# A change to a kernel

A Trainium2 kernel in raw Bass. Each change is traced through the code before it is run; then its result is given, and at the end why.

## The inputs

From the reference program:

~~~python
kernel_name = 'mk_vit_tower_d1_tok_img1024_r4_d382f7'
~~~

The reference program's inputs, by name, type and shape:

~~~text
x: float32 [16, 3, 96, 96]
L0_tok_W: float32 [256, 768]
L0_tok_b: float32 [256]
L0_attn_ln1_w: float32 [256]
L0_attn_ln1_b: float32 [256]
L0_attn_ln2_w: float32 [256]
L0_attn_ln2_b: float32 [256]
L0_attn_att_tmk: float32 [1, 1, 256]
L0_attn_att_tmv: float32 [1, 1, 256]
L0_attn_att_tmr: float32 [1, 1, 256]
L0_attn_time_decay: float32 [256]
L0_attn_time_first: float32 [256]
L0_attn_Wk: float32 [256, 256]
L0_attn_Wv: float32 [256, 256]
L0_attn_Wr: float32 [256, 256]
L0_attn_Wo: float32 [256, 256]
L0_attn_ffn_tmk: float32 [1, 1, 256]
L0_attn_ffn_tmr: float32 [1, 1, 256]
L0_attn_Wkey: float32 [1024, 256]
L0_attn_Wrec: float32 [256, 256]
L0_attn_Wval: float32 [256, 1024]
L0_ffn_w_gate: float32 [768, 256]
L0_ffn_w_up: float32 [768, 256]
L0_ffn_w_down: float32 [256, 768]
~~~

## The kernel

This version passes the check below. Parts that the changes do not touch are left out, as marked.

~~~python
import concourse.bass as bass
from concourse import mybir
from contextlib import ExitStack
P = 128
D = 256
FB = D // P
IMGS, TOK = 16, 36
NT = IMGS * TOK
# ... lines 9 to 19 stand in the diff
TP = TOK + 1
HK = 1024 // P
FF = 768
FK = FF // P
# ... lines 24 to 30 left out
LN_EPS = 1e-5
# ... lines 32 to 40 left out
def build(nc, patches_d, vecs_d, wtok_d, wk_d, wv_d, wr_d, wo_d, wrec_d, wkey_d, wval_d, wgate_d, wup_d,
# ... lines 42 to 48 left out
    with ctx:
        def sb(name, *shape, dtype=fp32):
            return ctx.enter_context(nc.sbuf_tensor(name, list(shape), dtype))
        def sem(name):
            return ctx.enter_context(nc.semaphore(name))
        front = sb("front", P, PK * (NT + D))
        patches = front[:, 0:PK * NT].rearrange("p (c k t) -> p c k t", c=CH, k=PK)
        wtok = front[:, PK * NT:PK * (NT + D)].rearrange("p (k n) -> p k n", k=PK)
        hidden = front[:, 0:HK * NT].rearrange("p (k t) -> p k t", t=NT)
        vecs = sb("vecs", P, len(VECS), FB)
        wk, wv, wr, wo, wrec = (sb(n, P, FB, D) for n in ("wk", "wv", "wr", "wo", "wrec"))
        wkey = sb("wkey", P, FB, HK * P)
        wval = sb("wval", P, HK, D)
        ffn_raw = sb("ffn_raw", P, 3, FF * D // P)
# ... lines 63 to 76 left out
        wo_mean = sb("wo_mean", P, FB, P)
# ... lines 78 to 89 left out
        dm, xk, xv, xr, tmp = (sb(n, P, CH, FB, CT) for n in ("dm", "xk", "xv", "xr", "tmp"))
# ... lines 91 to 104 left out
        den = plain(10)
        ea = plain(11)
        num = plain(5)
# ... lines 108 to 118 left out
        gate_f, sig_f = rows(xk), rows(xv)
        up_f, silu_f = ((rows(tmp)[:, 0, :], rows(tmp)[:, 1, :], rows(dm)[:, 0, :]),
                        (rows(xr)[:, 0, :], rows(xr)[:, 1, :], rows(dm)[:, 1, :]))
# ... lines 122 to 133 left out
        ps = ctx.enter_context(nc.psum_tensor("ps", [P, 8, 512], fp32))
        names = (["in_patch0_%d" % j for j in range(PIECES)] + ["in_wtok%d" % j for j in range(PIECES)]
                 + ["in_patch1"] + ["in_" + n for n in (
            "vecs", "wk", "wv", "wr", "wo", "wrec", "wkey", "wval", "ffn0", "ffn1", "ffn2")] + ["stored"])
        dma = {n: sem(n) for n in names}
        zeroed, const_ready, ident_ready = sem("zeroed"), sem("const_ready"), sem("ident_ready")
        wneg_ready, wseg_ready, floor_ready = sem("wneg_ready"), sem("wseg_ready"), sem("floor_ready")
        wo_sum_ready, wo_shift_ready = sem("wo_sum_ready"), sem("wo_shift_ready")
        wo_mean_ready, wo_ready = sem("wo_mean_ready"), sem("wo_ready")
        omean_done, omean_ready, h3_ready = sem("omean_done"), sem("omean_ready"), sem("h3_ready")
        bmax_ready, bscale_ready, binv_ready = sem("bmax_ready"), sem("bscale_ready"), sem("binv_ready")
        wround_ready, wq_ready = sem("wround_ready"), sem("wq_ready")
        wrow_ready, wrinv_ready, brel_ready = sem("wrow_ready"), sem("wrinv_ready"), sem("brel_ready")
        wt_done, wt_hi_ready, wt_lo_ready = sem("wt_done"), sem("wt_hi_ready"), sem("wt_lo_ready")
        (tok_done, mean_done, var_done, k_done, v_done, r_done, o_done, rec_done, key_done, val_done) = (
            sem(n) for n in ("tok_done", "mean_done", "var_done", "k_done", "v_done", "r_done", "o_done",
                             "rec_done", "key_done", "val_done"))
        gate_done, up_done, down_done = sem("gate_done"), sem("up_done"), sem("down_done")
        h_ready, dev_ready, sq_ready, ln_ready, rstd_ready = (
            sem(n) for n in ("h_ready", "dev_ready", "sq_ready", "ln_ready", "rstd_ready"))
        h_dve_ready, dev_half_ready, sq_half_ready, fold_ready = (
            sem(n) for n in ("h_dve_ready", "dev_half_ready", "sq_half_ready", "fold_ready"))
        norm_ready, x0_ready, hn_ready, dm_ready, mix_ready = (
            sem(n) for n in ("norm_ready", "x0_ready", "hn_ready", "dm_ready", "mix_ready"))
        kp_ready, v_ready, abs_ready, ea_ready, soft_ready, logsig_ready, sig_r_ready = (
            sem(n) for n in ("kp_ready", "v_ready", "abs_ready", "ea_ready", "soft_ready", "logsig_ready",
                             "sig_r_ready"))
        pp_ready, first_ready, arg0_ready, arg1_ready, diff_ready, exp01_ready, gain_ready = (
            sem(n) for n in ("pp_ready", "first_ready", "arg0_ready", "arg1_ready", "diff_ready", "exp01_ready",
# ... lines 163 to 170 stand in the diff
        mx_ready, mx1_ready, mxb_done, top_ready, scale_step, fac_ready, scale_ready = (
            sem(n) for n in ("mx_ready", "mx1_ready", "mxb_done", "top_ready", "scale_step",
                             "fac_ready", "scale_ready"))
        gate_f_ready, sig_f_ready, up_f_ready, silu_f_ready, silu_pool_ready, prod_pool_ready = (
            sem(n) for n in ("gate_f_ready", "sig_f_ready", "up_f_ready", "silu_f_ready", "silu_pool_ready",
                             "prod_pool_ready"))
        mxup_ready, mxsilu_ready = sem("mxup_ready"), sem("mxsilu_ready")
        xq_ready, xhi_ready, xlo_ready = sem("xq_ready"), sem("xhi_ready"), sem("xlo_ready")
        gate_ready, up_ready = sem("gate_ready"), sem("up_ready")
        gq_ready, sig_ready, sigq_ready, silu_ready = (
            sem(n) for n in ("gq_ready", "sig_ready", "sigq_ready", "silu_ready"))
        gq0_ready, uq_pool_ready, up_f5_ready, tq_pool_ready, tq0_ready, oq0_ready = (
            sem(n) for n in ("gq0_ready", "uq_pool_ready", "up_f5_ready", "tq_pool_ready", "tq0_ready",
                             "oq0_ready"))
        tq_ready, uq_ready, prod_ready, oq_ready, ohi_ready, olo_ready, out_sc_ready, out_ready = (
            sem(n) for n in ("tq_ready", "uq_ready", "prod_ready", "oq_ready", "ohi_ready", "olo_ready",
                             "out_sc_ready", "out_ready"))
        def cols(t, c):
            return t[:, c, :, :]
        def imgs(t, c, b=None):
            if b is None:
                return t[:, c, :, :].rearrange("p b (i t) -> p (b i) t", t=TOK)
            return t[:, c, b, :].rearrange("p (i t) -> p i t", t=TOK)
        def now(t, c, b=None):
            return t[:, c, :, 1:TP] if b is None else t[:, c, b * CI:(b + 1) * CI, 1:TP]
        def before(t, c, b=None):
            return t[:, c, :, 0:TOK] if b is None else t[:, c, b * CI:(b + 1) * CI, 0:TOK]
        def run(t, c):
            return t[:, c, :, :].rearrange("p i t -> p (i t)")
        def bank(n, count=1):
            return ps[:, n, 0:CT] if count == 1 else ps[:, n:n + count, 0:CT]
        def twice(ap):
            return ap.unsqueeze(1).to_broadcast([P, FB, CT])
        TOKB, MEAN1, VAR1 = (0, 2), (4, 6), (6, 7)
        KB, VB, RB = (0, 6), (2, 0), (4, 2)
# ... lines 206 to 212 stand in the diff
        MXB = 6
        block = ctx.enter_context(nc.Block())
# ... lines 215 to 228 stand in the diff
            sp.dma_start(wval[:, :, :], wval_d).then_inc(dma["in_wval"], 16)
            for i, w in ((1, wup_d), (2, wdown_d)):
                sp.dma_start(ffn_raw[:, i, :], w).then_inc(dma["in_ffn%d" % i], 16)
            for c in range(CH):
                for m in range(FB):
                    sp.wait_ge(out_ready, FB * c + m + 1)
                    sp.dma_start(out_d[:, m, c * CT:(c + 1) * CT], x0[:, c, m, :])\
                        .then_inc(dma["stored"], 16)
            sp.wait_ge(dma["stored"], 16 * CH * FB)
        @block.gpsimd
        def _(pool):
# ... lines 240 to 252 left out
            def to_int(dst, src, i, m, ready):
                pool.wait_ge(fac_ready, i + 1)
                pool.tensor_scalar(dst[:, m, :], src[:, m, :], fac[:, i:i + 1], 0.0, ALU.mult, ALU.add)\
                    .then_inc(ready, 1)
            for m in range(FK + 1):
                if 1 <= m < FK:
                    to_int(gate_q, gate, 1, m, gq_ready)
                if m:
                    pool.wait_ge(sig_ready, m)
                    pool.tensor_scalar(sig_q[:, m - 1, :], sig[:, m - 1, :], 65536.0, 0.0, ALU.mult, ALU.add)\
                        .then_inc(sigq_ready, 1)
            for j, m in enumerate(POOLED):
                pool.wait_ge(gate_f_ready, j + 1)
                pool.wait_ge(sig_f_ready, j + 1)
                pool.tensor_tensor(sig[:, m, :], sig_f[:, j, :], gate_f[:, j, :], ALU.mult)\
# ... lines 268 to 271 left out
            for j, m in enumerate(POOLED2):
                pool.wait_ge(silu_f_ready, j + 1)
                if m == 5:
                    pool.wait_ge(up_f5_ready, 1)
                else:
                    pool.wait_ge(up_f_ready, j + 1)
# ... lines 278 to 283 stand in the diff
            act.activation(wneg[:, :], decay, ACT.Exp).then_inc(wneg_ready, 1)
            act.wait_ge(const_ready, 3)
            def embed(c, b):
                act.wait_ge(tok_done, FB * c + b + 1)
                act.activation(h[:, c, b, :], bank(TOKB[c] + b), ACT.Identity,
                               bias=tok_b[:, b:b + 1]).then_inc(h_ready, 1)
            def square(n, c):
                if (n, c) in HALVED:
                    act.wait_ge(dev_half_ready, HALVED.index((n, c)) + 1)
                    act.activation(sq[:, c, 0, :], dev[:, c, 0, :], ACT.Square).then_inc(sq_half_ready, 1)
                    act.wait_ge(dev_ready, CH * n + c + 1)
                    act.activation(sq[:, c, 1, :], dev[:, c, 1, :], ACT.Square).then_inc(sq_ready, 1)
                else:
                    act.wait_ge(dev_ready, CH * n + c + 1)
                    act.activation(cols(sq, c), cols(dev, c), ACT.Square).then_inc(sq_ready, 1)
            def rstd(n, c):
                act.wait_ge(var_done, CH * n + c + 1)
                t = lnr[:, c, 0, :]
                act.activation(t, bank(VAR[n][c]), ACT.Ln, bias=eps1[:, :]).then_inc(ln_ready, 1)
                if n == 0:
                    act.activation(lnr[:, c, 1, :], bank(VAR[n][c]), ACT.Ln, bias=eps2[:, :],
                                   scale=1.0 + LN_EPS).then_inc(ln_ready, 1)
                    t = lnr[:, c, :, :]
                    act.wait_ge(ln_ready, 2 * (c + 1))
                else:
                    act.wait_ge(ln_ready, 2 * CH + CH * (n - 1) + c + 1)
                act.activation(t, t, ACT.Exp, scale=-0.5).then_inc(rstd_ready, 1)
            def key_out(c):
                act.wait_ge(k_done, c + 1)
                act.activation(kp[:, c, :, 1:TP].rearrange("p (b i) t -> p b i t", b=FB),
                               bank(KB[c], 2).rearrange("p b (i t) -> p b i t", t=TOK), ACT.Copy).then_inc(kp_ready, 1)
            def value_out(c):
                act.wait_ge(v_done, c + 1)
                act.activation(cols(v, c), bank(VB[c], 2), ACT.Copy).then_inc(v_ready, 1)
            def centre_out():
                act.wait_ge(wo_shift_ready, 1)
                for k in range(FB):
                    act.activation(wo_mean[:, k, :], mean_w[:, :], ACT.Copy, scale=wo_sum[:, k:k + 1])\
                        .then_inc(wo_mean_ready, 1)
                    act.activation(wo[:, k, :], wo[:, k, :], ACT.Identity, bias=wo_shift[:, k:k + 1])\
                        .then_inc(wo_ready, 1)
            def out_mean(c):
                act.wait_ge(omean_done, c + 1)
                act.activation(lnr[:, c, 1, :], bank(OMB[c]), ACT.Copy).then_inc(omean_ready, 1)
            def soft_abs(n, c):
                if n == 0:
# ... lines 330 to 342 stand in the diff
                act.activation(cols(ea, c), cols(ea, c), ACT.Exp).then_inc(sig_r_ready, 1)
            def exps01(c):
                act.wait_ge(arg0_ready, FB * (c + 1))
                act.wait_ge(arg1_ready, c + 1)
                act.activation(now(ex01, c), now(ex01, c), ACT.Exp).then_inc(exp01_ready, 1)
# ... lines 348 to 358 stand in the diff
                    act.wait_ge(wt_done, g + 1)
                    act.activation(flat[:, g * 512:(g + 1) * 512], ps[:, WTB[g], :], ACT.Copy)\
                        .then_inc(wt_hi_ready, 1)
            def relu(c, m):
# ... lines 363 to 365 left out
                act.activation(hidden[:, m, c * CT:(c + 1) * CT], bank(KEYB[m % 2]), ACT.Relu)\
# ... lines 367 to 375 left out
            embed(1, 1)
            centre_out()
            key_out(0)
            square(0, 1)
# ... lines 380 to 402 stand in the diff
            relu(0, 2)
            square_hidden(0, 0)
            square_hidden(0, 1)
            relu(0, 3)
# ... lines 407 to 413 stand in the diff
            square_hidden(0, 5)
            square_hidden(0, 6)
            relu(0, 7)
# ... lines 417 to 425 stand in the diff
            relu(1, 1)
            square_hidden(1, 0)
            relu(1, 2)
            square_hidden(1, 1)
# ... lines 430 to 436 stand in the diff
            relu(1, 6)
            relu(1, 7)
            square_hidden(1, 4)
            square_hidden(1, 5)
            square_hidden(1, 6)
            sigmoid_out(1, 1)
# ... lines 443 to 445 left out
            square(2, 1)
            weights_out(1, 3)
            rstd(2, 1)
            weights_out(3, 6)
# ... lines 450 to 455 stand in the diff
                    act.activation(dst[:, m, c * CT:(c + 1) * CT], bank(TILEB[(CH * m + c) % 6]), ACT.Copy,
                                   scale=wrow[:, i, m:m + 1]).then_inc(ready, 1)
            def to_int(dst, src, i, m, ready):
                act.activation(dst[:, m, :], src[:, m, :], ACT.Copy, scale=fac[:, i:i + 1]).then_inc(ready, 1)
# ... lines 460 to 465 left out
            for m in range(FK):
# ... lines 467 to 470 left out
                act.activation(sig[:, m, :], gate_q[:, m, :], ACT.Sigmoid, scale=sc[:, 1:2])\
# ... lines 472 to 496 left out
        def _(dve):
            def block_maxima(i):
                dve.wait_ge(dma["in_ffn%d" % i], 16)
                w3 = ffn_raw[:, i, :].rearrange("p (n q) -> p n q", q=QB)
                dve.tensor_reduce(bmax[:, i, :], w3, AX.X, ALU.max, apply_absolute_value=True)\
                    .then_inc(bmax_ready, 1)
            def block_scales(i):
                dve.wait_ge(bmax_ready, i + 1)
                dve.tensor_scalar(bmax[:, i, :], bmax[:, i, :], 1.0 / 7.0, TINY, ALU.mult, ALU.max)\
# ... lines 506 to 508 left out
            def round_weights(i):
                w3 = ffn_raw[:, i, :].rearrange("p (n q) -> p n q", q=QB)
# ... lines 511 to 514 left out
                dve.tensor_tensor(q3, w3, binv[:, i, :].unsqueeze(2).to_broadcast([P, NQB, QB]),
                                  ALU.mult).then_inc(wround_ready, 1)
            def row_scales(i):
# ... lines 518 to 524 left out
                dve.scalar_tensor_tensor(s3, s3, WTOP, wrinv[:, i, 0:blocks].unsqueeze(2)
                                         .to_broadcast([P, blocks, NQB // blocks]), ALU.mult, ALU.mult)\
                    .then_inc(brel_ready, 1)
                dve.tensor_scalar(wrow[:, i, 0:blocks], wrow[:, i, 0:blocks], 1.0 / WTOP, None, ALU.mult)\
                    .then_inc(wrow_ready, 1)
            def rescale(i):
                w3 = ffn_raw[:, i, :].rearrange("p (n q) -> p n q", q=QB)
# ... lines 532 to 534 left out
                dve.tensor_tensor(w3, q3, bmax[:, i, :].unsqueeze(2).to_broadcast([P, NQB, QB]),
                                  ALU.mult).then_inc(wq_ready, 1)
            def weights_low(g0, g1):
                flat, low = (t[:, :, :].rearrange("p a b -> p (a b)") for t in (ffn_hi, ffn_lo))
                for g in range(g0, g1):
                    s = slice(g * 512, (g + 1) * 512)
                    dve.wait_ge(wt_hi_ready, g + 1)
                    dve.tensor_tensor(low[:, s], ps[:, WTB[g], :], flat[:, s], ALU.subtract)\
                        .then_inc(wt_lo_ready, 1)
            def local_max(c):
                dve.wait_ge(norm_ready, 2 * CH + c + 1)
                dve.tensor_reduce(mx[:, 0, c:c + 1], cols(dev, c), AX.XY, ALU.max, apply_absolute_value=True)\
                    .then_inc(mx_ready, 1)
            def embed(c, b):
                dve.wait_ge(dma["in_vecs"], 16)
                dve.wait_ge(tok_done, FB * c + b + 1)
                dve.tensor_scalar(h[:, c, b, :], bank(TOKB[c] + b), tok_b[:, b:b + 1], None,
                                  ALU.add).then_inc(h_dve_ready, 1)
            def deviation(n, c):
                dve.wait_ge(mean_done, (0, None, CH)[n] + c + 1)
                if (n, c) in HALVED:
                    dve.tensor_tensor(dev[:, c, 0, :], h[:, c, 0, :], bank(MEAN[n][c]), ALU.subtract)\
                        .then_inc(dev_half_ready, 1)
                    dve.tensor_tensor(dev[:, c, 1, :], h[:, c, 1, :], bank(MEAN[n][c]), ALU.subtract)\
                        .then_inc(dev_ready, 1)
                else:
                    dve.tensor_tensor(cols(dev, c), cols(h, c), twice(bank(MEAN[n][c])), ALU.subtract)\
                        .then_inc(dev_ready, 1)
            def fold_tokens(c):
                dve.wait_ge(h2_ready, FB * (c + 1))
                dve.tensor_tensor(dev[:, c, 0, :], h[:, c, 0, :], h[:, c, 1, :], ALU.add).then_inc(fold_ready, 1)
            def fold_squares(n, c):
                dve.wait_ge(sq_ready, CH * n + c + 1)
                dve.tensor_tensor(sq[:, c, 0, :], sq[:, c, 0, :], sq[:, c, 1, :], ALU.add).then_inc(fold_ready, 1)
            def normalise(n, c):
                dve.wait_ge(rstd_ready, CH * n + c + 1)
                dst = (tmp, xv, dev)[n]
                dve.tensor_tensor(cols(dst, c), cols(dev, c), twice(lnr[:, c, 1 if n == 0 else 0, :]), ALU.mult)\
                    .then_inc(norm_ready, 1)
            def outer_norm(c):
                dve.wait_ge(rstd_ready, c + 1)
                dve.tensor_tensor(cols(x0, c), cols(dev, c), twice(lnr[:, c, 0, :]), ALU.mult)\
                    .then_inc(x0_ready, 1)
            def affine(n, c):
                dve.wait_ge(norm_ready, CH * n + c + 1)
                for b in range(FB):
                    w, o = ((ln1_w, ln1_b), (ln2_w, ln2_b))[n]
                    dve.tensor_scalar(now(hn, c, b), imgs(tmp if n == 0 else xv, c, b), w[:, b:b + 1], o[:, b:b + 1],
                                      ALU.mult, ALU.add).then_inc(hn_ready, 1)
            def shift(n, c):
                dve.wait_ge(hn_ready, FB * (CH * n + c + 1))
                dve.tensor_tensor(imgs(dm, c), now(hn, c), before(hn, c), ALU.subtract).then_inc(dm_ready, 1)
# ... lines 587 to 594 stand in the diff
            def maxima(c):
                dve.wait_ge(kp_ready, c + 1)
                dve.tensor_tensor_scan(run(pp, c), wseg[:, :, :, :].rearrange("p b i t -> p (b i t)"), run(kp, c), NEG,
                                       ALU.add, ALU.max).then_inc(pp_ready, 1)
            def first_maxima(c):
                dve.wait_ge(pp_ready, c + 1)
                for b in range(FB):
                    s = slice(b * CI, (b + 1) * CI)
                    dve.tensor_scalar(pp[:, c, s, 0:1], kp[:, c, s, 1:2], floor[:, b:b + 1], None, ALU.add)\
                        .then_inc(first_ready, 1)
            def exponents(c):
                dve.wait_ge(first_ready, FB * (c + 1))
                for b in range(FB):
                    dve.scalar_tensor_tensor(now(ex[0], c, b), before(pp, c, b), wneg[:, b:b + 1],
                                             now(pp, c, b), ALU.add, ALU.subtract).then_inc(arg0_ready, 1)
                dve.tensor_tensor(now(ex[1], c), now(kp, c), now(pp, c), ALU.subtract).then_inc(arg1_ready, 1)
            def bonus_exponents(c):
                dve.wait_ge(first_ready, FB * (c + 1))
                for b in range(FB):
                    dve.scalar_tensor_tensor(now(gain, c, b), now(kp, c, b), first[:, b:b + 1],
                                             before(pp, c, b), ALU.add, ALU.subtract).then_inc(diff_ready, 1)
            def arrival(c):
                dve.wait_ge(exp01_ready, c + 1)
                dve.wait_ge(v_ready, c + 1)
                dve.tensor_tensor(now(ev, c), now(ex[1], c), imgs(v, c), ALU.mult).then_inc(ev_ready, 1)
            def weight_state(c):
                dve.wait_ge(exp01_ready, c + 1)
                dve.tensor_tensor_scan(run(bb, c), run(ex[0], c), run(ex[1], c), 0.0, ALU.mult, ALU.add)\
                    .then_inc(weight_ready, 1)
            def value_state(c):
                dve.wait_ge(ev_ready, c + 1)
                dve.tensor_tensor_scan(run(aa, c), run(ex[0], c), run(ev, c), 0.0, ALU.mult, ALU.add)\
                    .then_inc(value_ready, 1)
            def denominator(c):
                dve.wait_ge(gain_ready, c + 1)
                dve.wait_ge(weight_ready, c + 1)
                dve.scalar_tensor_tensor(imgs(den, c), now(gain, c), GAIN_TOP, before(bb, c), ALU.min, ALU.add)\
                    .then_inc(den_ready, 1)
            def numerator(c):
                dve.wait_ge(gain_ready, c + 1)
                dve.wait_ge(v_ready, c + 1)
                dve.scalar_tensor_tensor(imgs(num, c), now(gain, c), GAIN_TOP, imgs(v, c), ALU.min, ALU.mult)\
                    .then_inc(bonus_ready, 1)
# ... lines 638 to 655 stand in the diff
                    dve.wait_ge(o_done, FB * c + b + 1)
                    last = dve.tensor_tensor(dev[:, c, b, :], x0[:, c, b, :], bank(OB[c] + b), ALU.add)
                    if b == 0 and (1, c) in HALVED:
                        last.then_inc(dev_half_ready, 1)
                last.then_inc(dev_ready, 1)
            def square_relu(c, m):
                dve.wait_ge(relu_ready, HK * c + m + 1)
                t = hidden[:, m, c * CT:(c + 1) * CT]
                dve.tensor_tensor(t, t, t, ALU.mult).then_inc(hid_dve_ready, 1)
            def hx(c):
                dve.wait_ge(dev_ready, CH + c + 1)
                dve.tensor_tensor(cols(h, c), cols(h, c), cols(dev, c), ALU.add).then_inc(hx_ready, 1)
            def out_centre():
                dve.wait_ge(dma["in_wo"], 16)
                dve.tensor_reduce(wo_sum[:, :], wo[:, :, :], AX.X, ALU.add).then_inc(wo_sum_ready, 1)
                dve.wait_ge(wo_sum_ready, 1)
                dve.tensor_scalar(wo_shift[:, :], wo_sum[:, :], -1.0 / D, None, ALU.mult).then_inc(wo_shift_ready, 1)
            def add_mean(c):
                dve.wait_ge(h2_ready, FB * (c + 1))
                dve.wait_ge(omean_ready, c + 1)
                dve.tensor_tensor(cols(h, c), cols(h, c), twice(lnr[:, c, 1, :]), ALU.add).then_inc(h3_ready, 1)
            def channel_out(c):
                dve.wait_ge(sig_r_ready, CH + c + 1)
                dve.wait_ge(hx_ready, c + 1)
                for b in range(FB):
                    dve.wait_ge(val_done, FB * c + b + 1)
                    dve.tensor_tensor(xv[:, c, b, :], ea[:, c, b, :], bank(VALB[c] + b), ALU.mult)\
                        .then_inc(gated_ready, 1)
                    dve.wait_ge(gated_ready, FB * c + b + 1)
                    dve.tensor_tensor(h[:, c, b, :], h[:, c, b, :], xv[:, c, b, :], ALU.add).then_inc(h2_ready, 1)
            dve.wait_ge(const_ready, 9)
            dve.wait_ge(dma["in_vecs"], 16)
# ... lines 688 to 690 left out
            dve.tensor_scalar(wneg[:, :], wneg[:, :], -1.0, None, ALU.mult).then_inc(wneg_ready, 1)
# ... lines 692 to 694 left out
            for b in range(FB):
                dve.tensor_scalar(wseg[:, b, :, 1:TP], wseg[:, b, :, 1:TP], wneg[:, b:b + 1], None, ALU.add)\
# ... lines 697 to 716 left out
            normalise(0, 1)
            affine(0, 1)
            arrival(0)
            shift(0, 1)
# ... lines 721 to 732 stand in the diff
            residual(0)
            bonus_exponents(1)
            exponents(1)
            normalise(1, 0)
# ... lines 737 to 752 stand in the diff
            block_scales(1)
            fold_squares(1, 1)
            rescale(0)
            normalise(1, 1)
# ... lines 757 to 761 left out
            logsig(1, 0)
# ... lines 763 to 768 left out
            logsig(1, 1)
# ... lines 770 to 795 left out
            def scale(i, one):
                dve.wait_ge(top_ready, i + 1)
                small(dve.tensor_scalar(isc[:, i:i + 1], top[:, i:i + 1], 1.0 / QMAX, TINY if one is None else one[1],
                                        ALU.mult, ALU.max))
                dve.reciprocal(fac[:, i:i + 1], isc[:, i:i + 1]).then_inc(fac_ready, 1)
                dve.tensor_scalar(sc[:, i:i + 1], isc[:, i:i + 1], 1.0 if one is None else one[0], None, ALU.mult)\
                    .then_inc(scale_ready, 1)
            def worth(i, a, b):
                small(dve.tensor_scalar(raw[:, i:i + 1], a, b, None, ALU.mult))
                small(dve.reciprocal(unit[:, i:i + 1], raw[:, i:i + 1]))
                small(dve.tensor_scalar(unit[:, i:i + 1], unit[:, i:i + 1], TINY, None, ALU.mult))
# ... lines 807 to 810 left out
            scale(0, None)
            dve.wait_ge(fac_ready, 1)
            for c in range(CH):
                dve.tensor_scalar(cols(x_q, c), cols(dev, c), fac[:, 0:1], None, ALU.mult).then_inc(xq_ready, 1)
                dve.wait_ge(xq_ready, c + 1)
                dve.tensor_copy(cols(x_hi, c), cols(x_q, c)).then_inc(xhi_ready, 1)
                dve.wait_ge(xhi_ready, c + 1)
                dve.tensor_tensor(cols(x_lo, c), cols(x_q, c), cols(x_hi, c), ALU.subtract).then_inc(xlo_ready, 1)
# ... lines 819 to 832 left out
            scale(1, by_x)
            dve.wait_ge(fac_ready, 2)
            dve.tensor_scalar(gate_q[:, 0, :], gate[:, 0, :], fac[:, 1:2], None, ALU.mult).then_inc(gq0_ready, 1)
# ... lines 836 to 874 left out
            def up_product(m):
                dve.tensor_tensor(up[:, m, :], silu_q[:, m, :], up_q[:, m, :], ALU.mult).then_inc(prod_ready, 1)
            dve.wait_ge(fac_ready, 4)
            dve.tensor_scalar(silu_q[:, 0, :], sig[:, 0, :], fac[:, 3:4], None, ALU.mult).then_inc(tq0_ready, 1)
# ... lines 879 to 897 left out
            dve.tensor_scalar(prod_q[:, 0, :], up[:, 0, :], fac[:, 4:5], None, ALU.mult).then_inc(oq0_ready, 1)
            for m in range(FK):
# ... lines 900 to 905 left out
                dve.tensor_tensor(prod_lo[:, m, :], prod_q[:, m, :], prod_hi[:, m, :], ALU.subtract)\
                    .then_inc(olo_ready, 1)
                if m == 2:
                    dve.wait_ge(scale_ready, 5)
                    dve.tensor_scalar(out_sc[:, :], wrow[:, 2, 0:FB], sc[:, 4:5], None, ALU.mult)\
# ... lines 911 to 917 left out
            for c in range(CH):
                for m in range(FB):
                    dve.wait_ge(down_done, FB * c + m + 1)
                    dve.scalar_tensor_tensor(x0[:, c, m, :], bank(FB * c + m), out_sc[:, m:m + 1], h[:, c, m, :],
                                             ALU.mult, ALU.add).then_inc(out_ready, 1)
        @block.tensor
        def _(pe):
            def product(dst, w, src, m, c, blocks):
                for k in range(blocks):
                    last = pe.matmul(dst, w[:, k, m * P:(m + 1) * P], src[:, c, k, :], start=(k == 0), stop=(k == blocks - 1))
                return last
            def embed_first():
                for k in range(PK):
                    if k * PIECES % PK == 0:
                        pe.wait_ge(dma["in_wtok%d" % (k * PIECES // PK)], 16)
                        pe.wait_ge(dma["in_patch0_%d" % (k * PIECES // PK)], 16)
                    for m in range(FB):
                        last = pe.matmul(bank(TOKB[0] + m), wtok[:, k, m * P:(m + 1) * P], patches[:, 0, k, :],
                                         start=(k == 0), stop=(k == PK - 1))
                        if k == PK - 1:
                            last.then_inc(tok_done, 1)
            def embed(c, m, k0, k1):
                if (c, m, k0) == (1, 0, 0):
                    pe.wait_ge(dma["in_patch1"], 16)
                for k in range(k0, k1):
                    last = pe.matmul(bank(TOKB[c] + m), wtok[:, k, m * P:(m + 1) * P], patches[:, c, k, :],
                                     start=(k == 0), stop=(k == PK - 1))
                if k1 == PK:
                    last.then_inc(tok_done, 1)
            def spread(dst, src, c):
                for k in range(FB):
                    last = pe.matmul(dst, mean_w[:, :], src[:, c, k, :], start=(k == 0),
                                     stop=(k == FB - 1))
                return last
            def project(w, src, banks, done, c):
                for m in range(FB):
                    last = product(bank(banks[c] + m), w, src, m, c, FB)
                last.then_inc(done, 1)
            def key_head(c):
                if c == 0:
                    pe.wait_ge(dma["in_wk"], 16)
                    pe.wait_ge(h_ready, 1)
                    pe.wait_ge(h_dve_ready, 1)
                else:
                    pe.wait_ge(ln_ready, 2 * CH)
                pe.wait_ge(mix_ready, 3 * FB * c + FB)
                project(wk, xk, KB, k_done, c)
            def value_head(c):
                if c == 0:
                    pe.wait_ge(dma["in_wv"], 16)
                    pe.wait_ge(h_ready, 1 + FB)
                else:
                    pe.wait_ge(kp_ready, 1)
                pe.wait_ge(mix_ready, 3 * FB * c + 2 * FB)
                project(wv, xv, VB, v_done, c)
            def receptance_head(c, m):
                if c == 0:
                    pe.wait_ge(dma["in_wr"], 16)
                    pe.wait_ge(dev_ready, 1)
                else:
                    pe.wait_ge(v_ready, 1)
                pe.wait_ge(mix_ready, 3 * FB * (c + 1))
                product(bank(RB[c] + m), wr, xr, m, c, FB).then_inc(r_done, 1)
            def weights(g0, g1):
                for g in range(g0, g1):
                    i = g // 3
                    pe.wait_ge(wq_ready, i + 1)
                    if g == 0:
                        pe.wait_ge(ident_ready, 1)
                        pe.wait_ge(logsig_ready, 2 * CH)
# ... lines 988 to 990 left out
                    for j in range(4):
                        k, m = divmod(4 * (g % 3) + j, mb)
                        last = pe.transpose(ps[:, WTB[g], j * P:(j + 1) * P],
                                            ffn_raw[:, i, (m * kb + k) * P:(m * kb + k + 1) * P], ident[:, :])
                    last.then_inc(wt_done, 1)
# ... lines 996 to 1015 stand in the diff
            def half_var(n, c):
                pe.wait_ge(sq_half_ready, HALVED.index((n, c)) + 1)
                half_mean(bank(VAR[n][c]), sq, c, 0)
                pe.wait_ge(sq_ready, CH * n + c + 1)
                half_mean(bank(VAR[n][c]), sq, c, 1).then_inc(var_done, 1)
            def mean1(c):
                pe.wait_ge(h_ready, FB * c + 1)
                if c == 0:
                    half_mean(bank(MEAN1[0]), h, 0, 0)
                    pe.wait_ge(h_dve_ready, 1)
                    half_mean(bank(MEAN1[0]), h, 0, 1).then_inc(mean_done, 1)
                else:
                    pe.wait_ge(ln_ready, 2)
                    spread(bank(MEAN1[c]), h, c).then_inc(mean_done, 1)
            def var1():
                pe.wait_ge(sq_ready, 2)
                spread(bank(VAR1[1]), sq, 1).then_inc(var_done, 1)
            pe.wait_ge(const_ready, 1)
            def spread_fold(dst, src, c, count):
                pe.wait_ge(fold_ready, count)
                return pe.matmul(dst, mean_w[:, :], src[:, c, 0, :], start=True, stop=True)
# ... lines 1037 to 1048 stand in the diff
                spread_fold(bank(VAR2[1]), sq, 1, 1).then_inc(var_done, 1)
            def mean3_fold():
                spread_fold(bank(MEAN3[0]), dev, 0, 2).then_inc(mean_done, 1)
            def var3_fold():
                spread_fold(bank(VAR3[0]), sq, 0, 3).then_inc(var_done, 1)
            def receptance(c):
# ... lines 1055 to 1068 stand in the diff
                    if n >= 2:
                        pe.wait_ge(relu_ready, n - 1)
                    product(bank(KEYB[m % 2]), wkey, xk, m, c, FB).then_inc(key_done, 1)
# ... lines 1072 to 1078 stand in the diff
                for k in range(k0, k1):
                    if m == 0 and k < ACT_SQ[c]:
                        pe.wait_ge(hid_ready, sum(ACT_SQ[:c]) + k + 1)
                    elif m == 0:
                        pe.wait_ge(hid_dve_ready, HK * c - sum(ACT_SQ[:c]) + k - ACT_SQ[c] + 1)
                    last = pe.matmul(bank(VALB[c] + m), wval[:, k, m * P:(m + 1) * P],
                                     hidden[:, k, c * CT:(c + 1) * CT], start=(k == 0), stop=(k == HK - 1))
                if k1 == HK:
                    last.then_inc(val_done, 1)
            def mean3(b):
# ... lines 1089 to 1091 left out
                last = half_mean(bank(MEAN3[1]), h, 1, b)
                if b == FB - 1:
                    last.then_inc(mean_done, 1)
            warm(9, 7)
# ... lines 1096 to 1100 left out
            embed(1, 1, 0, 6)
            key_head(0)
            mean1(1)
            value_head(0)
# ... lines 1105 to 1119 stand in the diff
            keys(0, 5, 8)
# ... lines 1121 to 1127 stand in the diff
            keys(1, 4, 8)
            mean3_fold()
            values(1, 0, 0, 8)
            values(1, 1, 0, 8)
# ... lines 1132 to 1138 left out
            def spread_maxima(i):
                pe.wait_ge(mx1_ready, i + 1)
                if i == 0:
                    pe.wait_ge(dev_ready, 3 * CH)
# ... lines 1143 to 1151 left out
            def split_product(dst, w, hi, lo, ks, m, c, start, stop, lo_ready=None, count=0):
                ws = slice(m * P, (m + 1) * P)
# ... lines 1154 to 1156 left out
                if lo_ready is not None:
                    pe.wait_ge(lo_ready, count)
                for k in ks:
                    last = pe.matmul(dst, w[0][:, k, ws], lo(k, c), start=False, stop=stop and k == ks[-1])
                return last
# ... lines 1162 to 1167 stand in the diff
                        pe.wait_ge(before_ready, CH * FK - 6 + n + 1)
                    if n >= 6:
                        pe.wait_ge(ready, n - 5)
                    lo_ready = xlo_ready if m == 0 and w is wgate else None
                    if lo_ready is not None:
                        pe.wait_ge(xhi_ready, c + 1)
                    split_product(bank(TILEB[n % 6]), w, tokens(x_hi), tokens(x_lo), range(FB), m, c, True, True, lo_ready, c + 1)\
# ... lines 1175 to 1182 stand in the diff
            expand(wup, up_done, up_ready, range(UP_EARLY), gate_ready)
            spread_maxima(1)
            expand(wup, up_done, up_ready, range(UP_EARLY, CH * FK), gate_ready)
            spread_maxima(2)
            pe.wait_ge(up_ready, CH * FK)
            pe.wait_ge(mxsilu_ready, 4)
            warm(WARM3, 7)
# ... lines 1190 to 1192 left out
            warm(WARM5, 7)
            spread_maxima(4)
            warm(WARM6, 7)
            def down(c, m, k):
                pe.wait_ge(ohi_ready, k + 1)
                pe.wait_ge(wt_lo_ready, 7 + 3 * k // FK)
                last = split_product(bank(FB * c + m), wdown, products(prod_hi), products(prod_lo), (k,), m, c, k == 0, k == FK - 1,
                                     olo_ready, k + 1)
                if k == FK - 1:
                    last.then_inc(down_done, 1)
# ... lines 1203 to 1211 left out
def kernel(**inputs):
# ... lines 1213 to 1222 left out
    arrays = {
        "patches": x.reshape(PK, P, CH, CT).transpose(1, 2, 0, 3),
        "vecs": np.stack([g[n].reshape(FB, P) for n in VECS]).transpose(2, 0, 1),
        "wtok": inner(g["L0_tok_W"].T),
        "wk": inner(g["L0_attn_Wk"].T), "wv": inner(g["L0_attn_Wv"].T), "wr": inner(g["L0_attn_Wr"].T),
        "wo": inner(g["L0_attn_Wo"].T), "wrec": inner(g["L0_attn_Wrec"].T), "wkey": inner(g["L0_attn_Wkey"].T),
# ... lines 1229 to 1241 left out
~~~

## The check

Each version is built for the chip and then run in the instruction-level simulator with its race detector on. The run must end, and the outputs must be finite and agree with the reference within bounds. A version can fail by a data race, a semaphore race, a deadlock, NaN or inf, wrong values, a read of memory that it has not written, or a refusal by the build. The simulator fills memory that was never written with NaN and refuses most reads of bytes that still belong to an earlier tile.

## Change 1, to the kernel above

~~~diff
--- before.py
+++ after.py
@@ -9,11 +9,9 @@
 PATCH = 3 * 16 * 16
 PK = PATCH // P
 WARM = 9
-WARM1 = 12
-WARM2 = 18
 WARM3 = 3
-WARM4, WARM5, WARM6 = 8, 12, 6
-PIECES = 3
+WARM4, WARM5, WARM6 = 3, 12, 6
+PIECES = 6
 CH = 2
 CI = IMGS // CH
 CT = NT // CH
@@ -163,8 +161,8 @@
                              "gain_ready"))
         ev_ready, weight_ready, value_ready, den_ready, bonus_ready, num_ready = (
             sem(n) for n in ("ev_ready", "weight_ready", "value_ready", "den_ready", "bonus_ready", "num_ready"))
-        lnden_ready, quot_ready, scaled_ready, rw_ready = (
-            sem(n) for n in ("lnden_ready", "quot_ready", "scaled_ready", "rw_ready"))
+        rneg_ready, joint_ready, lnden_ready, rw_ready = (
+            sem(n) for n in ("rneg_ready", "joint_ready", "lnden_ready", "rw_ready"))
         hx_ready, relu_ready, hid_ready, hid_dve_ready = (
             sem(n) for n in ("hx_ready", "relu_ready", "hid_ready", "hid_dve_ready"))
         gated_ready, h2_ready = sem("gated_ready"), sem("h2_ready")
@@ -206,7 +204,7 @@
         WTB = (0, 1, 4, 5, 0, 1, 0, 5, 4)
         OB, VAR2, RECB, KEYB, VALB = (4, 0), (7, 1), (4, 0), (2, 3), (6, 4)
         MEAN3, VAR3 = (6, 2), (7, 3)
-        OMB = (6, 0)
+        OMB = (7, 3)
         MEAN, VAR = (MEAN1, None, MEAN3), (VAR1, VAR2, VAR3)
         HALVED = ((0, 0), (1, 0), (2, 1))
         TILEB = (2, 3, 4, 5, 0, 1)
@@ -215,14 +213,13 @@
         @block.sync
         def _(sp):
             for j in range(PIECES):
-                s = slice(j * PK // PIECES, (j + 1) * PK // PIECES)
-                sp.dma_start(wtok[:, s, :], wtok_d[:, s, :]).then_inc(dma["in_wtok%d" % j], 16)
-                sp.dma_start(patches[:, 0, s, :], patches_d[:, 0, s, :]).then_inc(dma["in_patch0_%d" % j], 16)
-            sp.dma_start(ffn_raw[:, 0, :], wgate_d).then_inc(dma["in_ffn0"], 16)
+                sp.dma_start(patches[:, 0, j, :], patches_d[:, 0, j, :]).then_inc(dma["in_patch0_%d" % j], 16)
+            sp.wait_ge(dma["in_patch0_1"], 16)
             sp.dma_start(patches[:, 1, :, :], patches_d[:, 1, :, :]).then_inc(dma["in_patch1"], 16)
             sp.dma_start(wk[:, :, :], wk_d).then_inc(dma["in_wk"], 16)
             sp.dma_start(wv[:, :, :], wv_d).then_inc(dma["in_wv"], 16)
             sp.dma_start(wr[:, :, :], wr_d).then_inc(dma["in_wr"], 16)
+            sp.dma_start(ffn_raw[:, 0, :], wgate_d).then_inc(dma["in_ffn0"], 16)
             sp.dma_start(wo[:, :, :], wo_d).then_inc(dma["in_wo"], 16)
             sp.dma_start(wrec[:, :, :], wrec_d).then_inc(dma["in_wrec"], 16)
             sp.dma_start(wkey[:, :, :], wkey_d).then_inc(dma["in_wkey"], 16)
@@ -278,6 +275,8 @@
                 pool.tensor_tensor(up[:, m, :], silu_f[j], up_f[j], ALU.mult).then_inc(prod_pool_ready, 1)
         @block.scalar
         def _(act):
+            for j in range(PIECES):
+                act.dma_start(wtok[:, j, :], wtok_d[:, j, :]).then_inc(dma["in_wtok%d" % j], 16)
             act.dma_start(vecs[:, :, :], vecs_d).then_inc(dma["in_vecs"], 16)
             act.preload_act_table_set("natural_log_exp_and_others")
             act.wait_ge(dma["in_vecs"], 16)
@@ -330,13 +329,17 @@
                     act.wait_ge(r_done, FB * (c + 1))
                 else:
                     act.wait_ge(rec_done, c + 1)
-                    act.wait_ge(scaled_ready, c + 1)
+                    act.wait_ge(logsig_ready, c + 1)
+                    act.wait_ge(rw_ready, c + 1)
                 act.activation(cols(ea, c), bank((RB, RECB)[n][c], 2), ACT.Abs).then_inc(abs_ready, 1)
+            def soft_neg(c):
+                act.wait_ge(r_done, FB * (c + 1))
+                act.activation(cols(xr, c), bank(RB[c], 2), ACT.Relu, scale=-1.0).then_inc(rneg_ready, 1)
             def soft_exp(n, c):
                 act.wait_ge(abs_ready, CH * n + c + 1)
                 act.activation(cols(ea, c), cols(ea, c), ACT.Exp, scale=-1.0).then_inc(ea_ready, 1)
-            def soft_log(n, c):
-                act.wait_ge(ea_ready, CH * n + c + 1)
+            def soft_log(c):
+                act.wait_ge(ea_ready, CH + c + 1)
                 act.activation(cols(ea, c), cols(ea, c), ACT.Ln, bias=1.0).then_inc(soft_ready, 1)
             def sigmoid_out(n, c):
                 act.wait_ge(logsig_ready, CH * n + c + 1)
@@ -348,11 +351,9 @@
             def gain_out(c):
                 act.wait_ge(diff_ready, FB * (c + 1))
                 act.activation(now(gain, c), now(gain, c), ACT.Exp).then_inc(gain_ready, 1)
-            def quotient(c):
-                act.wait_ge(den_ready, c + 1)
+            def joint_log(c):
+                act.wait_ge(joint_ready, c + 1)
                 act.activation(cols(den, c), cols(den, c), ACT.Ln).then_inc(lnden_ready, 1)
-                act.wait_ge(lnden_ready, c + 1)
-                act.activation(cols(den, c), cols(den, c), ACT.Exp, scale=-1.0).then_inc(quot_ready, 1)
             def weights_out(g0, g1):
                 flat = ffn_hi[:, :, :].rearrange("p a b -> p (a b)")
                 for g in range(g0, g1):
@@ -380,23 +381,21 @@
             value_out(0)
             rstd(0, 1)
             soft_abs(0, 0)
+            soft_neg(0)
             exps01(0)
             gain_out(0)
             soft_exp(0, 0)
-            quotient(0)
+            joint_log(0)
+            sigmoid_out(0, 0)
             key_out(1)
-            soft_log(0, 0)
             soft_abs(0, 1)
-            sigmoid_out(0, 0)
+            soft_neg(1)
             soft_exp(0, 1)
             square(1, 0)
             value_out(1)
             rstd(1, 0)
             gain_out(1)
             exps01(1)
-            soft_log(0, 1)
-            out_mean(0)
-            sigmoid_out(0, 1)
             soft_abs(1, 0)
             relu(0, 0)
             relu(0, 1)
@@ -407,7 +406,8 @@
             square_hidden(0, 2)
             relu(0, 4)
             square_hidden(0, 3)
-            quotient(1)
+            joint_log(1)
+            sigmoid_out(0, 1)
             square_hidden(0, 4)
             relu(0, 5)
             relu(0, 6)
@@ -417,9 +417,8 @@
             square_hidden(0, 7)
             square(1, 1)
             rstd(1, 1)
-            out_mean(1)
             soft_exp(1, 0)
-            soft_log(1, 0)
+            soft_log(0)
             sigmoid_out(1, 0)
             relu(1, 0)
             soft_abs(1, 1)
@@ -430,7 +429,7 @@
             relu(1, 3)
             soft_exp(1, 1)
             relu(1, 4)
-            soft_log(1, 1)
+            soft_log(1)
             relu(1, 5)
             square_hidden(1, 2)
             square_hidden(1, 3)
@@ -450,6 +449,8 @@
             def sigmoid_table():
                 act.preload_act_table_set("sigmoid_and_others")
             sigmoid_table()
+            for c in range(CH):
+                out_mean(c)
             def evacuate(dst, i, done, ready, m):
                 for c in range(CH):
                     act.wait_ge(done, CH * m + c + 1)
@@ -587,8 +588,6 @@
             def mix(n, c, j):
                 dve.wait_ge(dm_ready, CH * n + c + 1)
                 dst, m = (((xk, tmk), (xv, tmv), (xr, tmr)) if n == 0 else ((xr, ftmr), (xk, ftmk)))[j]
-                if n == 1 and j == 1:
-                    dve.wait_ge(omean_done, c + 1)
                 for b in range(FB):
                     dve.scalar_tensor_tensor(imgs(dst, c, b), imgs(dm, c, b), m[:, b:b + 1],
                                              before(hn, c, b), ALU.mult, ALU.add).then_inc(mix_ready, 1)
@@ -638,18 +637,25 @@
                 dve.wait_ge(bonus_ready, c + 1)
                 dve.wait_ge(value_ready, c + 1)
                 dve.tensor_tensor(imgs(num, c), imgs(num, c), before(aa, c), ALU.add).then_inc(num_ready, 1)
+            def joint(c):
+                dve.wait_ge(den_ready, c + 1)
+                dve.wait_ge(ea_ready, c + 1)
+                dve.scalar_tensor_tensor(cols(den, c), cols(ea, c), 1.0, cols(den, c), ALU.add, ALU.mult)\
+                    .then_inc(joint_ready, 1)
             def logsig(n, c):
-                dve.wait_ge(soft_ready, CH * n + c + 1)
-                dve.scalar_tensor_tensor(cols(ea, c), bank((RB, RECB)[n][c], 2), 0.0, cols(ea, c), ALU.min,
-                                         ALU.subtract).then_inc(logsig_ready, 1)
-            def scaled(c):
+                if n == 0:
+                    dve.wait_ge(rneg_ready, c + 1)
+                    dve.wait_ge(lnden_ready, c + 1)
+                    dve.scalar_tensor_tensor(cols(ea, c), cols(xr, c), -1.0, cols(den, c), ALU.mult,
+                                             ALU.subtract).then_inc(logsig_ready, 1)
+                else:
+                    dve.wait_ge(soft_ready, c + 1)
+                    dve.scalar_tensor_tensor(cols(ea, c), bank(RECB[c], 2), 0.0, cols(ea, c), ALU.min,
+                                             ALU.subtract).then_inc(logsig_ready, 1)
+            def rwkv(c):
                 dve.wait_ge(num_ready, c + 1)
                 dve.wait_ge(sig_r_ready, c + 1)
-                dve.tensor_tensor(cols(num, c), cols(num, c), cols(ea, c), ALU.mult).then_inc(scaled_ready, 1)
-            def rwkv(c):
-                dve.wait_ge(quot_ready, c + 1)
-                dve.wait_ge(scaled_ready, c + 1)
-                dve.tensor_tensor(cols(xk, c), cols(num, c), cols(den, c), ALU.mult).then_inc(rw_ready, 1)
+                dve.tensor_tensor(cols(tmp, c), cols(num, c), cols(ea, c), ALU.mult).then_inc(rw_ready, 1)
             def residual(c):
                 dve.wait_ge(x0_ready, c + 1)
                 for b in range(FB):
@@ -721,12 +727,12 @@
             weight_state(0)
             mix(0, 1, 0)
             denominator(0)
+            joint(0)
             mix(0, 1, 1)
             mix(0, 1, 2)
             value_state(0)
+            numerator(0)
             logsig(0, 0)
-            numerator(0)
-            scaled(0)
             rwkv(0)
             maxima(1)
             first_maxima(1)
@@ -737,16 +743,16 @@
             affine(1, 0)
             shift(1, 0)
             mix(1, 0, 0)
-            logsig(0, 1)
             mix(1, 0, 1)
             outer_norm(1)
             weight_state(1)
             arrival(1)
             value_state(1)
             denominator(1)
+            joint(1)
             row_scales(0)
             numerator(1)
-            scaled(1)
+            logsig(0, 1)
             rwkv(1)
             block_maxima(1)
             residual(1)
@@ -996,20 +1002,15 @@
             def wkv_out(c):
                 if c == 0:
                     pe.wait_ge(wo_ready, FB)
-                    pe.wait_ge(logsig_ready, 1)
+                    pe.wait_ge(rneg_ready, 1)
                 else:
                     pe.wait_ge(v_ready, CH)
                 pe.wait_ge(rw_ready, c + 1)
                 for m in range(FB):
-                    product(bank(OB[c] + m), wo, xk, m, c, FB).then_inc(o_done, 1)
+                    product(bank(OB[c] + m), wo, tmp, m, c, FB).then_inc(o_done, 1)
             def warm(count, b):
                 for _ in range(count):
                     pe.matmul(ps[:, b, 0:P], mean_w[:, :], mean_w[:, :], start=True, stop=True)
-            def warm_heads():
-                warm(WARM1, 6)
-            def warm_mix():
-                pe.wait_ge(v_ready, CH)
-                warm(WARM2, 1)
             def half_mean(dst, src, c, b):
                 return pe.matmul(dst, mean_w[:, :], src[:, c, b, :], start=(b == 0),
                                  stop=(b == FB - 1))
@@ -1037,12 +1038,8 @@
             def out_means(c):
                 if c == 0:
                     pe.wait_ge(wo_mean_ready, FB)
-                    pe.wait_ge(ln_ready, 2 * CH)
-                    pe.wait_ge(kp_ready, CH)
-                else:
-                    pe.wait_ge(dev_ready, CH + 2)
                 for k in range(FB):
-                    last = pe.matmul(bank(OMB[c]), wo_mean[:, k, :], xk[:, c, k, :],
+                    last = pe.matmul(bank(OMB[c]), wo_mean[:, k, :], tmp[:, c, k, :],
                                      start=(k == 0), stop=(k == FB - 1))
                 last.then_inc(omean_done, 1)
             def var2():
@@ -1055,14 +1052,13 @@
                 if c == 0:
                     pe.wait_ge(dma["in_wrec"], 16)
                 else:
-                    pe.wait_ge(omean_ready, CH)
                     pe.wait_ge(ln_ready, 3 * CH)
                 pe.wait_ge(mix_ready, 3 * FB * CH + 2 * FB * c + FB)
                 project(wrec, xr, RECB, rec_done, c)
             def keys(c, m0, m1):
                 if (c, m0) == (0, 0):
                     pe.wait_ge(dma["in_wkey"], 16)
-                    pe.wait_ge(logsig_ready, CH)
+                    pe.wait_ge(rneg_ready, CH)
                 pe.wait_ge(mix_ready, 3 * FB * CH + 2 * FB * (c + 1))
                 for m in range(m0, m1):
                     n = HK * c + m
@@ -1072,7 +1068,6 @@
             def values(c, m, k0=0, k1=HK):
                 if c == 0:
                     pe.wait_ge(dma["in_wval"], 16)
-                    pe.wait_ge(omean_ready, 1)
                     pe.wait_ge(ln_ready, 2 * CH + 1)
                 else:
                     pe.wait_ge(logsig_ready, CH + 1)
@@ -1105,15 +1100,12 @@
             var1()
             receptance_head(0, 0)
             receptance_head(0, 1)
-            warm_heads()
             key_head(1)
             receptance_head(1, 0)
             receptance_head(1, 1)
             value_head(1)
             wkv_out(0)
-            out_means(0)
             half_var(1, 0)
-            warm_mix()
             receptance(0)
             keys(0, 0, 5)
             values(0, 0, 0, 4)
@@ -1121,7 +1113,6 @@
             wkv_out(1)
             values(0, 0, 4, 8)
             var2()
-            out_means(1)
             values(0, 1, 0, 8)
             receptance(1)
             keys(1, 0, 4)
@@ -1162,6 +1153,8 @@
             def expand(w, done, ready, ns, before_ready=None):
                 for n in ns:
                     m, c = divmod(n, CH)
+                    if n == 1 and before_ready is None:
+                        pe.wait_ge(omean_ready, CH)
                     if 2 <= n < 6 and before_ready is None:
                         pe.wait_ge(wt_lo_ready, n + 1)
                     if n < 6 and before_ready is not None:
@@ -1175,8 +1168,9 @@
                         .then_inc(done, 1)
             pe.wait_ge(dev_ready, 3 * CH)
             pe.wait_ge(ln_ready, 4 * CH)
-            warm(4, 2)
+            out_means(0)
             spread_maxima(0)
+            out_means(1)
             warm(WARM4, 2)
             pe.wait_ge(wt_lo_ready, 3)
             expand(wgate, gate_done, gate_ready, range(CH * FK))
~~~

### Trace

1. Diff in order.
- Constants: WARM1 and WARM2 go, WARM4 is 3, PIECES is 6.
- Semaphores: quot_ready and scaled_ready go; rneg_ready and joint_ready come.
- OMB moves from banks (6, 0) to (7, 3).
- Sync queue: six patches pieces, a wait on in_patch0_1, ffn0 later. Scalar queue: six wtok pieces.
- ACT: soft_abs(1, c) waits on logsig and rw; soft_neg writes xr; soft_log is for n=1 only; joint_log replaces quotient; out_mean moves behind sigmoid_table.
- DVE: mix loses its omean_done wait; joint is new; logsig(0, c) reads xr and den; rwkv writes tmp; calls are reordered.
- PE: wkv_out and out_means read tmp; warm_heads and warm_mix go; out_means moves to the FFN head; the waits of receptance, keys, values and expand change.

2. Loads. PATCH = 768, so PK = 6. In embed_first, `k * PIECES % PK` is 0 for every k, and the index is k, so k=0, k=3 and k=5 wait for pieces 0, 3 and 5 of wtok and patches. All twelve are waited on at 16 each, one DMA per semaphore. embed(1, ..) has in_patch1. The Trainium skill says that issuing engines do not order DMAs, and nothing here needs it to. hidden overlays front, but relu follows key_done on a PE queue that has waited for all these loads.

3. Arithmetic of the joint form. ea = exp(-|r|), den becomes (1+ea)·den, then its log; xr = relu(-r), so -xr = min(r, 0). logsig(0) gives min(r,0) - ln((1+e)·den), and its Exp is sigmoid(r)/den. rwkv multiplies by num: the old value. den grows by at most 2; GAIN_TOP is unseen, so its headroom is not checkable.

4. DVE/ACT handshakes. joint waits den_ready c+1 and ea_ready c+1; soft_exp runs as (0,0), (0,1), (1,0), (1,1), so counts 1 and 2 belong to n=0. joint_log waits joint_ready, logsig waits lnden_ready and rneg_ready, and sigmoid_out waits logsig_ready 1 or 2. soft_log(c) waits ea_ready 3+c, and logsig(1, c) soft_ready c+1, as soft_ready now counts only two. Each same-engine read after write (den in joint, num in rwkv) has its semaphore.

5. Is ea overwritten too early? soft_abs(1, c) rewrites ea after rwkv read it: `act.wait_ge(rw_ready, c + 1)` settles that.

6. Is xr free for soft_neg? PE's last read is receptance_head; `r_done` FB*(c+1) is 2 or 4, exactly both blocks. The next writer is mix(1, c, 0). For c=0, logsig(0,0) precedes it on DVE; for c=1, logsig(0,1) comes before the n=1 normalise(1,1); in both, rwkv(c) stands between them and waits sig_r_ready c+1, which sigmoid_out raises behind its logsig_ready wait, so the read of xr is done. The operands are fp32 [P,2,CT] and legal: Relu from PSUM on ACT, two SBUF inputs from partition 0 on DVE.

7. Is tmp free for rwkv? affine(0, 0) and affine(0, 1) both precede rwkv(0) on DVE, and the waits of shift(0, 0) and shift(0, 1) on hn_ready, also ahead of rwkv(0), show their reads done. wkv_out waits rw_ready. tmp must now live until out_means; up_f overlays rows 0 and 1 of tmp. Any up_f filling needs up products, issued on PE after out_means(1), and expand n=1 waits omean_ready 2. Lines 91 to 104 and 122 to 133 could hold further views over tmp; they are left out. xk loses its wkv_out and out_means readers, so mix(1, c, 1) needs only the key_head read done, which maxima(c) has through kp_ready.

8. Removed waits, bank by bank.
- out_means(0) carried ln_ready 4 and kp_ready 2 ahead of half_var(1, 0), which writes bank 7, one of KB[1] = 6,7. Does half_var now overrun key_out(1)? It waits sq_half_ready 2, from square(1, 0), which on ACT stands after key_out(1). The FIFO closes it.
- values(0, 0) writes bank 6 and lost omean_ready 1. OMB no longer uses 6, and ln_ready 5 comes from rstd(1,0), after key_out(1).
- wkv_out(0) writes banks 4,5 after rneg_ready 1; soft_abs read them earlier on ACT. keys(0, ..) writes 2,3 after rneg_ready 2, likewise past RB[1].
- receptance(1) writes 0,1: ln_ready 6 covers VAR2[1] in bank 1; residual(1) read OB[1] before the fold that leads there.
- warm_mix had v_ready 2; wkv_out(1), the next writer of banks 0 and 1, has its own wait.

9. New OMB banks. Bank 7 was VALB[0]+1 and VAR3[0]; bank 3 was KEYB and VAR3[1]. `pe.wait_ge(ln_ready, 4 * CH)` means rstd(2, 0) and rstd(2, 1) have read VAR3, and dev_ready 6 puts DVE past channel_out. After out_means(1), the next write of bank 3 is expand n=1 (TILEB[1] = 3), guarded by `pe.wait_ge(omean_ready, CH)`. The later warm(.., 7) follows that wait. warm(WARM4, 2) uses bank 2. Bank use is disjoint or ordered, which matters as the skill says any two engines on one bank and quadrant at once collide.

10. Deadlock, first half. DVE reaches joint(0) after denominator(0); ACT has done gain_out(0) and soft_exp(0,0). ACT then sits in joint_log(0) and sigmoid_out(0,0); DVE needs nothing more from ACT until logsig(0,0), whose rneg and lnden are done. key_out(1) follows, and maxima(1) comes after rwkv(0), so there is no cycle. square(1,0) needs residual(0), from wkv_out(0), from rw_ready 1: satisfied. For c=1: joint(1) needs gain_ready 2 and ea_ready 2, both ahead of relu(0,0) on ACT. joint_log(1) comes after relu(0,4) and square_hidden(0,3); PE supplies these from keys(0, 0, 5), which need rneg_ready 2 and mix(1, 0, 1), ahead of joint(1). keys(0, 5, 8) needs relu_ready 6 for n=7, from relu(0,5) after sigmoid_out(0,1), which waits only on DVE's logsig(0,1). wkv_out(1) follows. No cycle.

11. Deadlock, tail. out_mean now stands on ACT after weights_out(3, 6), needing wt_done 6. expand at n=5 already needs wt_lo_ready 6, so those transposes precede it on PE. out_means(1) stands after spread_maxima(0), which needs mx1_ready 1, hence the maxima. Could DVE hold add_mean ahead of local_max, waiting on omean_ready? The calls are left out. fold_tokens and deviation read h without h3_ready, so add_mean cannot sensibly precede them; the final loop needs the added h, so a late call fits. Where exactly it stands is not printed, so this stays the one open cycle.

12. lnr[:, c, 1, :]: normalise(0, c) read it long before omean_done; out_mean writes it afterwards, and add_mean waits omean_ready. Centred wo leaves only a per-token mean missing, which the n=2 normalisation removes, so delaying the addition does not change values.

13. Weighing: no printed line shows a fault. The riskiest new access is out_means reading tmp late into banks 7 and 3; `pe.wait_ge(ln_ready, 4 * CH)` and the omean_ready wait in expand close it. What remains is the unseen place of add_mean (a hang) and unseen views over tmp (a race). The forecast is a pass.

Verdict before the run: it passes the check (chance of passing: 82 in 100).

### Result

The version passed the check.

## Why change 1 passed

A near version deadlocked:

~~~text
DeadlockException: Deadlock detected!
simulate(): machine quiescent with 18 timeline(s) still parked — deadlock:
  core 0 I-1058: parked on SemWait { wait: SyncWait { sync_type: semaphore, id: 181, ant_name: Some("logsig_ready"), wait_mode: sem_ge_imm, wait_value: Some(2), wait_reg: None }, receive_overhead_ns: 12 }
  core 0 I-219: parked on SemWait { wait: SyncWait { sync_type: semaphore, id: 181, ant_name: Some("logsig_ready"), wait_mode: sem_ge_imm, wait_value: Some(2), wait_reg: None }, receive_overhead_ns: 8 }
[cut]
~~~

From that version to this one (the hunks that bear on the fault; 2 others are left out):

~~~diff
--- before.py
+++ after.py
@@ -329,6 +330,10 @@
                 else:
                     act.wait_ge(rec_done, c + 1)
+                    act.wait_ge(logsig_ready, c + 1)
                     act.wait_ge(rw_ready, c + 1)
                 act.activation(cols(ea, c), bank((RB, RECB)[n][c], 2), ACT.Abs).then_inc(abs_ready, 1)
+            def soft_neg(c):
+                act.wait_ge(r_done, FB * (c + 1))
+                act.activation(cols(xr, c), bank(RB[c], 2), ACT.Relu, scale=-1.0).then_inc(rneg_ready, 1)
             def soft_exp(n, c):
                 act.wait_ge(abs_ready, CH * n + c + 1)
@@ -377,11 +382,13 @@
             rstd(0, 1)
             soft_abs(0, 0)
+            soft_neg(0)
             exps01(0)
             gain_out(0)
             soft_exp(0, 0)
             joint_log(0)
+            sigmoid_out(0, 0)
             key_out(1)
             soft_abs(0, 1)
-            sigmoid_out(0, 0)
+            soft_neg(1)
             soft_exp(0, 1)
             square(1, 0)
@@ -390,5 +397,4 @@
             gain_out(1)
             exps01(1)
-            sigmoid_out(0, 1)
             soft_abs(1, 0)
             relu(0, 0)
@@ -402,4 +408,5 @@
             square_hidden(0, 3)
             joint_log(1)
+            sigmoid_out(0, 1)
             square_hidden(0, 4)
             relu(0, 5)
@@ -638,9 +645,12 @@
             def logsig(n, c):
                 if n == 0:
+                    dve.wait_ge(rneg_ready, c + 1)
                     dve.wait_ge(lnden_ready, c + 1)
+                    dve.scalar_tensor_tensor(cols(ea, c), cols(xr, c), -1.0, cols(den, c), ALU.mult,
+                                             ALU.subtract).then_inc(logsig_ready, 1)
                 else:
                     dve.wait_ge(soft_ready, c + 1)
-                dve.scalar_tensor_tensor(cols(ea, c), bank((RB, RECB)[n][c], 2), 0.0, cols((den, ea)[n], c), ALU.min,
-                                         ALU.subtract).then_inc(logsig_ready, 1)
+                    dve.scalar_tensor_tensor(cols(ea, c), bank(RECB[c], 2), 0.0, cols(ea, c), ALU.min,
+                                             ALU.subtract).then_inc(logsig_ready, 1)
             def rwkv(c):
                 dve.wait_ge(num_ready, c + 1)
@@ -1049,5 +1059,5 @@
                 if (c, m0) == (0, 0):
                     pe.wait_ge(dma["in_wkey"], 16)
-                    pe.wait_ge(logsig_ready, CH)
+                    pe.wait_ge(rneg_ready, CH)
                 pe.wait_ge(mix_ready, 3 * FB * CH + 2 * FB * (c + 1))
                 for m in range(m0, m1):
~~~

The place most likely to break is the handshake for c=1. `logsig(0, 1)` now needs `dve.wait_ge(lnden_ready, c + 1)`, and only `joint_log(1)` on ACT raises that count to 2. `joint_log(1)` stands after `relu(0, 4)`, so after keys on PE. Anything ahead of it, on ACT or on PE, that waits for `logsig_ready` 2 closes a cycle.

The near version had two such waits: `sigmoid_out(0, 1)` before `soft_abs(1, 0)` on ACT, and `pe.wait_ge(logsig_ready, CH)` in `keys`. Its message shows two instructions parked on `logsig_ready` with value 2. I-1058 and I-219 are likely these two; the message does not name engines. The rule comes from the code: an engine queue cannot pass a wait whose increment depends on an instruction behind it.

This version moves `sigmoid_out(0, 1)` behind `joint_log(1)`. `keys` waits on `rneg_ready` instead, raised by `soft_neg`, which follows `soft_abs` on ACT. At 2 it shows that banks 2 and 3 have been read. Since `logsig(0, c)` now takes `xr` and no PSUM bank, keys may overwrite them early. Both edits are needed: with only the ACT move, `relu(0, 0)` would still wait for keys and keys for `logsig_ready` 2 (not run).

On a chip. No chip run of this version is shown, and a pass in the simulator leaves that open.

The trace in hindsight. The forecast was right. Step 10 decided it: it placed `joint_log(1)` after `relu(0, 4)`, supplied by `keys(0, 0, 5)` on `rneg_ready` 2, and `sigmoid_out(0, 1)` after that. Step 8 gave the bank reason, RB[1] being 2 and 3. 

Steps 7 and 11 rested on left-out lines: further views over `tmp`, and the place of `add_mean` on DVE. The pass shows that neither made a race or a hang in the simulator. Step 3's open headroom of `den` under `GAIN_TOP` gave no failure on the test's inputs; other inputs were not run.

To carry over. When a value that releases a PSUM bank is made to depend on a later instruction of another engine, list every wait on its semaphore for that count and check that none stands, on any queue, ahead of what that instruction needs.
